# A change to a kernel

A Trainium2 kernel in raw Bass. Each change is traced through the code before it is run; then its result is given, and at the end why.

## The inputs

The reference program's inputs, by name, type and shape:

~~~text
L0_attn_x: float32 [4, 1024, 128]
L0_attn_Wq: float32 [128, 128]
L0_attn_bq: float32 [128]
L0_attn_Wk: float32 [128, 128]
L0_attn_bk: float32 [128]
L0_attn_Wv: float32 [128, 128]
L0_attn_bv: float32 [128]
L0_attn_Wo: float32 [128, 128]
L0_attn_bo: float32 [128]
L0_ffn_centroids: float32 [8, 128]
L0_ffn_ln_g: float32 [8, 128]
L0_ffn_ln_b: float32 [8, 128]
L0_ffn_W1: float32 [8, 128, 512]
L0_ffn_b1: float32 [8, 512]
L0_ffn_W2: float32 [8, 512, 128]
L0_ffn_b2: float32 [8, 128]
L1_attn_Wq: float32 [128, 1024]
L1_attn_Wk: float32 [128, 1024]
L1_attn_Wv: float32 [128, 1024]
L1_attn_Wproj: float32 [1024, 128]
L1_attn_q_rms_w: float32 [64]
L1_attn_k_rms_w: float32 [64]
L1_attn_omega: float32 [16]
L1_attn_u: float32 [16, 64]
L1_ffn_w1_w: float32 [512, 128]
L1_ffn_w1_s: float32 [512]
L1_ffn_w2_w: float32 [512, 128]
L1_ffn_w2_s: float32 [512]
L1_ffn_h1_w: float32 [512, 512]
L1_ffn_h1_s: float32 [512]
L1_ffn_h2_w: float32 [512, 512]
L1_ffn_h2_s: float32 [512]
L1_ffn_w3_w: float32 [128, 512]
L1_ffn_w3_s: float32 [128]
~~~

## The kernel

This version passes the check below. Parts that the changes do not touch are left out, as marked.

~~~python
from contextlib import ExitStack
from itertools import chain
import numpy as np
import concourse.bass as bass
from concourse import mybir
from concourse.alu_op_type import AluOpType as ALU
ACT = mybir.ActivationFunctionType
AX = mybir.AxisListType
F32 = mybir.dt.float32
F32R = mybir.dt.float32r
BF16 = mybir.dt.bfloat16
P = 128
BANK = 512
CHUNK = 512
TILES = CHUNK // P
# ... lines 16 to 20 left out
class Lane:
    def __init__(self, nc, engine, name, per):
        self.sem, self.engine, self.per, self.base, self.n = nc.alloc_semaphore(name), engine, per, per, 0
# ... lines 24 to 27 left out
    def did(self, instruction, k=1):
        instruction.then_inc(self.sem, k)
        self.n += k
        return self.n
    def need(self, engine, number):
        if not (isinstance(self.base, int) and self.base + number == 0):
            engine.wait_ge(self.sem, self.base + number)
def settle(*lanes):
    found, said = [x.n for x in lanes], [x.per for x in lanes]
# ... lines 37 to 39 left out
    for n, _ in enumerate(main):
# ... lines 41 to 45 left out
    for _ in side:
        pass
def barrier(nc):
    nc.all_engine_barrier()
def sbuf(nc, ctx, name, shape, dt=F32):
    return ctx.enter_context(nc.sbuf_tensor(name, shape, dt))
def attention(nc, ps, const, tag, qh, ql, kh, kl, extra, v_of, y_of, groups, heads, seq):
    NB = 4
    W = seq
    IT = seq // P
    HC = seq // BANK
    two = ql is not None and heads == 2
    wide = P // heads
    R = 4 * heads if heads > 2 else 12
    units = [(c, j) for c in range(HC) for j in range((c + 1) * BANK // P)]
    U = len(units) * heads
    assert U % R == 0 and HC == 2 and groups % NB == 0
    RING = 3
    rows = [(t, j0) for t in range(IT) for j0 in range(0, (t + 1) * P, BANK)]
    CH = len(rows) * heads
    assert CH % RING == 0 and U % RING == 0
    n_load = len(qh) + len(kh) + 1 + len(extra) + (len(ql) + len(kl) if two else 0)
    with ExitStack() as ctx:
        QA = [sbuf(nc, ctx, f"{tag}QA{b}", [P, heads, W], F32R) for b in range(NB)]
        KA = [sbuf(nc, ctx, f"{tag}KA{b}", [P, heads, W], F32R) for b in range(NB)]
        QB = [sbuf(nc, ctx, f"{tag}QB{b}", [P, heads, W], F32R) for b in range(NB)] if two else None
        KB = [sbuf(nc, ctx, f"{tag}KB{b}", [P, heads, W], F32R) for b in range(NB)] if two else None
        V = [sbuf(nc, ctx, f"{tag}V{b}", [P, IT, P]) for b in range(NB)]
        prob = sbuf(nc, ctx, f"{tag}prob", [P, R, BANK])
# ... lines 75 to 80 left out
        else:
            den = sbuf(nc, ctx, f"{tag}den", [P, BANK])
        rec = sbuf(nc, ctx, f"{tag}rec", [P, TILES * heads])
# ... lines 84 to 108 left out
        stored = [nc.alloc_semaphore(f"{tag}_stored{c}") for c in range(HC)]
# ... lines 110 to 121 left out
        def load(g, b, first=True, second=True):
            parts = []
            if first:
                parts += [(QA, r, s) for r, s in qh] + [(KA, r, s) for r, s in kh]
                if two:
                    parts += [(QB, r, s) for r, s in ql] + [(KB, r, s) for r, s in kl]
            if second:
                parts += [(KA if k else QA, r, s) for k, r, s in extra]
            for buf, (r0, r1), src in parts:
                nc.sync.dma_start(buf[b][r0:r1, :, :].bitcast(F32), src(g)).then_inc(ld[b], 16)
            if first:
                nc.sync.dma_start(V[b][:, :, :], v_of(g)).then_inc(ld[b], 16)
        def loaded(engine, r, b):
            engine.wait_ge(ld[b], (r + 1) * 16 * n_load)
        def maxima(g, r, b, h, t, j0):
# ... lines 137 to 145 left out
            diag = j1 == (t + 1) * P
# ... lines 147 to 155 left out
        def turn_maxima(g, b, ahead):
# ... lines 157 to 160 left out
            if ahead:
                nc.tensor.wait_ge(s1_free, (g + 1) * CH + RING + 1)
            nc.tensor.transpose(S1[0][0:heads * IT, 0:P], mx[:, b % 2, :, :].rearrange("p h t -> p (h t)"), const["ident"][:, :]).then_inc(t_full, 1)
            nc.vector.wait_ge(t_full, g + 1)
            nc.vector.tensor_scalar(negT[:, b, :], S1[0][0:heads * IT, 0:P], -1.0, None, ALU.mult).then_inc(neg_full, 1)
            nc.sync.wait_ge(neg_full, g + 2)
            nc.sync.dma_start(QA[b][MAXROW:MAXROW + 1, :, :].bitcast(F32), negT[:, b, :].bitcast(F32)).then_inc(row_full[b], 16)
# ... lines 168 to 170 left out
        def exponentials(g, r, b, u, h):
# ... lines 172 to 176 left out
            off = max(0, j * P - c * BANK)
            i0, i1 = c * BANK + off, (c + 1) * BANK
            s = S2[k % RING][:, off:BANK]
            diag = j * P >= c * BANK
# ... lines 181 to 186 left out
                last = nc.tensor.matmul(S2[k % RING][:, off:off + P], const["identb"][:, :], const["mask_ji_add"][:, :],
                                        start=False, stop=True)
            last.then_inc(s2_full, 1)
            if diag and not added:
                nc.vector.wait_ge(s2_full, n + 1)
                tile = s[:, 0:P]
                nc.vector.tensor_tensor(tile, tile, const["mask_ji"][:, :], ALU.min).then_inc(s2_masked, 1)
# ... lines 194 to 199 left out
            nc.scalar.activation(prob[:, k % R, off:BANK], s, ACT.Exp).then_inc(p_full, 1)
        def add_up(g, u, h):
            c, j = units[u]
            k = u * heads + h
            off = max(0, j * P - c * BANK)
            pool, total = nc.gpsimd, sums[:, c, h, :]
            if j == 0:
                if h == 0:
                    pool.wait_ge(d_turned, g * HC + c + 1)
                pool.wait_ge(p_full, g * U + k + 1 + RING)
                pool.tensor_tensor(total, prob[:, k % R, :], const["zero"][:, :], ALU.add).then_inc(summed, 1)
                return
            pool.wait_ge(p_full, g * U + k + 1 + RING)
            pool.wait_ge(summed, g * U + k + R - heads + 1)
            pool.tensor_tensor(total[:, off:BANK], total[:, off:BANK], prob[:, k % R, off:BANK], ALU.add).then_inc(summed, 1)
        def values(g, b, u):
            c, j = units[u]
            off = max(0, j * P - c * BANK)
            first, final = j == 0, u + 1 == len(units) or units[u + 1][0] != c
            if first:
                nc.tensor.wait_ge(o_done, g * HC + c + 1)
            nc.tensor.wait_ge(p_full, g * U + (u + 1) * heads + RING)
# ... lines 222 to 226 left out
        def copy_den(g, c):
# ... lines 228 to 231 left out
            nc.scalar.activation(den[:, :], O, ACT.Copy).then_inc(d_copied, 1)
        def turn_den(g, c):
            if two:
                nc.tensor.wait_ge(summed, g * U + sum(1 for x in units if x[0] <= c) * heads + R)
# ... lines 236 to 243 left out
                    last = nc.tensor.matmul(D[:, t * heads:(t + 1) * heads], den[:, t * P:(t + 1) * P], const["pick"][:, 0:heads],
                                            start=True, stop=True)
            last.then_inc(d_turned, 1)
            nc.vector.wait_ge(d_turned, g * HC + c + 1 + DA)
            nc.vector.reciprocal(rec[:, :], D[:, 0:TILES * heads]).then_inc(r_full, 1)
            nc.vector.wait_ge(r_full, (g * HC + c) * 2 + 1)
            nc.vector.tensor_copy(recw[:, :, :], rec[:, :].unsqueeze(2).to_broadcast([P, TILES * heads, wide])).then_inc(r_full, 1)
        def spread(g, c):
# ... lines 252 to 257 left out
            nc.scalar.activation(recb[:, :], D, ACT.Copy).then_inc(rb_copied, 1)
        def normalise(g, c):
            nc.vector.wait_ge(rb_copied, g * HC + c + 1)
            nc.vector.wait_ge(stored[c], (g + 1) * 16)
            nc.vector.tensor_tensor(oT[:, c, :], O, recb[:, :], ALU.mult).then_inc(o_done, 1)
            nc.sync.wait_ge(o_done, g * HC + c + 2)
            nc.sync.dma_start(y_of(g, c), oT[:, c, :]).then_inc(stored[c], 16)
# ... lines 265 to 321 left out
        def step(g, r, b, r1, r2, more, most):
            b1, b2 = (b + 1) % NB, (b + 2) % NB
            ahead = Maxima(g + 2, r2, b2, most, more)
# ... lines 325 to 330 left out
        for b in range(NB):
            n = n_zero = 0
            load(b, b, second=False)
            for buf, pos, engine, copy in ((QA, const["qpos"], nc.vector, nc.vector.tensor_copy), (KA, const["kpos"], nc.gpsimd, nc.scalar.copy)):
# ... lines 335 to 337 left out
                if not two:
                    engine.memset(buf[b][32:POS, :, :].bitcast(F32), 0.0).then_inc(setup[b], 1)
                    n += 1
                    for h in range(0, heads, 2):
                        nc.scalar.dma_start(buf[b][24:32, h:h + 2, :].bitcast(F32), const["zeros"].partition_broadcast(8)).then_inc(zeroed[b], 16)
# ... lines 343 to 348 left out
        Maxima(0, 0, 0, turn=False).give(1)
        ahead = Maxima(1, 0, 1)
# ... lines 351 to 360 left out
            step((body - 1) * NB + b, body - 1, b, body - 1, body - 1, b < 3, b < 2)
        for n in range(lag + 2):
            for action, of_before, x in plan(0, n):
                if of_before:
                    do(action, groups - 1, NB - 1, 1, x)
        for c in range(HC):
# ... lines 367 to 398 stand in the diff
    for kind, _, _ in order:
        freed.append(freed[-1] + (kind != "den"))
    def unit(g, u):
        return g * NU + u
    def added(g, u):
        return g * (NU - CH) + sum(1 for c, j in units[:u] if j)
    with ExitStack() as ctx:
        QA, KA, QB, KB = ([sbuf(nc, ctx, f"a1{n}{b}", [P, 2, S], F32R) for b in range(NB)] for n in ("QA", "KA", "QB", "KB"))
        V = [sbuf(nc, ctx, f"a1V{b}", [P, IT, P]) for b in range(NB)]
# ... lines 408 to 432 stand in the diff
            tok, dims = slice(n * S, n * S + S), slice(m * P, m * P + P)
            heads_of = lambda name, part: scr[name][part, dims, tok].rearrange("(h d) i -> d h i", d=dim)
            if x >= NB:
                nc.sync.wait_ge(valued, unit(x - NB, NU - 1) + 1)
            for buf, r0, src in ((KA, 0, heads_of("k1", 0)), (QA, 0, heads_of("q1", 0)),
                                 (KA, EXT, scr["g1"].rearrange("(a h) n -> a h n", a=4)[:, m * 2:m * 2 + 2, tok]),
                                 (KB, 0, heads_of("k1", 1)), (KB, dim, heads_of("k1", 0)),
                                 (QB, 0, heads_of("q1", 0)), (QB, dim, heads_of("q1", 1))):
                n_rows = src.shape[0]
                nc.sync.dma_start(buf[b][r0:r0 + n_rows, :, :].bitcast(F32), src).then_inc(loaded[b], 16)
            nc.sync.dma_start(V[b][:, :, :], scr["v1"][tok, dims].rearrange("(t p) n -> p t n", p=P)).then_inc(loaded[b], 16)
# ... lines 444 to 461 stand in the diff
                kind, x, k = order[d]
                b, bank = x % NB, SD[d % RING]
                if d >= RING:
                    if order[d - RING][0] == "den":
                        pe.wait_ge(den_kept, order[d - RING][1] + 1)
                    else:
                        pe.wait_ge(job_free, freed[d - RING + 1])
                if kind == "max":
                    h, t, j0 = rows[k]
                    j1 = min((t + 1) * P, j0 + BANK)
                    if k == 0:
                        pe.wait_ge(loaded[b], (x // NB + 1) * 16 * N_LOAD)
                        if x == 0:
                            pe.wait_ge(c_set, SETS)
                    last = pe.matmul(bank[:, 0:j1 - j0], QA[b][0:ROW, h, t * P:(t + 1) * P], KA[b][0:ROW, h, j0:j1], start=True, stop=True)
# ... lines 477 to 514 stand in the diff
                                     start=j == 0, stop=u == LAST[c])
                last.then_inc(valued, 1)
            for d in range(len(ahead)):
                job(d)
            d = len(ahead)
            for g, u in slots:
                if g < G:
                    scores(g, u)
# ... lines 523 to 529 stand in the diff
            c, j = units[u]
            return total[g % 2][c] if j == 0 else prob[added(g, u) % NP]
        def vector_program():
            dve = nc.vector
            def job(d):
                kind, x, k = order[d]
                bank = SD[d % RING]
                if kind == "den":
                    return
                dve.wait_ge(job_full, d + 1)
                if kind == "max":
                    h, t, j0 = rows[k]
                    w = min((t + 1) * P, j0 + BANK) - j0
                    if j0 + w == (t + 1) * P:
                        dve.memset(spare[:, d % RING:d % RING + 1], 0.0)
                        dve.tensor_tensor_reduce(bank[:, 0:w], bank[:, 0:w], const["mask_ij"][:, BANK - w:BANK], 1.0, LOWEST, ALU.add, ALU.max,
                                                 mx[:, x % 2, h, t:t + 1]).then_inc(job_free, 1)
                    else:
                        dve.tensor_reduce(mx2[:, x % 2, h, t - IT // 2:t - IT // 2 + 1], bank[:, 0:w], axis=AX.X, op=ALU.max).then_inc(job_free, 1)
                    if k == NM - 1:
# ... lines 550 to 631 stand in the diff
                for u, (c, j) in enumerate(units):
# ... lines 633 to 639 stand in the diff
                        pool.wait_ge(summed, added(g, u))
# ... lines 641 to 661 stand in the diff
    V.need(nc.vector, after)
    for t in range(TILES):
        V.did(nc.vector.bn_stats(stats[:, t, :], x[:, t, :]))
    V.need(nc.vector, V.n)
    nc.vector.memset(spare[:, 0:1], 0.0)
    for t in range(TILES):
# ... lines 668 to 686 left out
def turn(nc, T, A, src, bank, dst, ident):
    for t in range(TILES):
        last = nc.tensor.transpose(bank[:, t * P:(t + 1) * P], src[:, t, :], ident)
# ... lines 690 to 692 left out
def project0(nc, ps, const, ins, scr, tokens, heads):
# ... lines 694 to 696 left out
    with ExitStack() as ctx:
# ... lines 698 to 706 left out
        sem = lambda n: nc.alloc_semaphore(f"p0_{n}")
        w_in, x_in, stored = sem("w_in"), [sem("x_in0"), sem("x_in1")], [sem("stored0"), sem("stored1")]
        turned = sem("turned")
        xT_full = sem("xT_full")
        product = sem("product")
        qk_full = sem("qk_full")
        high_full = sem("high_full")
        v_full = sem("v_full")
        low_full = sem("low_full")
        scaled = sem("scaled")
# ... lines 717 to 720 left out
        def load(c, r, p):
            nc.sync.wait_ge(turned, c + 1)
            nc.sync.dma_start(x[:, p, :, :], ins["x"][bass.ds(c * CHUNK, CHUNK), :].rearrange("(t p) d -> p t d", p=P)).then_inc(x_in[p], 16)
        def transpose(c, r, p):
# ... lines 725 to 731 left out
            nc.scalar.activation(xT[:, p, :], ps[:, p, :], ACT.Copy).then_inc(xT_full, 1)
        def project(c, r, p):
# ... lines 734 to 740 left out
            nc.scalar.wait_ge(stored[p], (r + 1) * 16 * STORES)
# ... lines 742 to 745 left out
            for n in range(2):
                nc.scalar.wait_ge(qk_full, c * 2 + n + 3)
                nc.scalar.activation(high[:, p, n, :], full[:, p, n, :], ACT.Copy).then_inc(high_full, 1)
            nc.vector.wait_ge(stored[p], (r + 1) * 16 * STORES)
            for t in range(TILES):
                nc.vector.wait_ge(product, c * 6 + t + 15)
                nc.vector.tensor_tensor(v[:, p, t, :], ps[:, 4 + t, :], bv[:, :], ALU.add).then_inc(v_full, 1)
# ... lines 753 to 755 left out
        def store(c, r, p):
            at = bass.ds(c * CHUNK, CHUNK)
            nc.sync.wait_ge(v_full, c * 4 + 8)
            nc.sync.wait_ge(low_full, c * 2 + 6)
            nc.sync.dma_start(scr["v0"][at, :].rearrange("(t p) n -> p t n", p=P), v[:, p, :, :]).then_inc(stored[p], 16)
            for n, name in enumerate(("q0", "k0")):
                nc.sync.dma_start(scr[name][0, :, at], high[:, p, n, :].bitcast(F32)).then_inc(stored[p], 16)
                nc.sync.dma_start(scr[name][1, :, at], low[:, p, n, :].bitcast(F32)).then_inc(stored[p], 16)
# ... lines 764 to 771 left out
        nc.vector.tensor_scalar(bq[:, :], bq[:, :], scale, None, ALU.mult).then_inc(scaled, 1)
# ... lines 773 to 785 left out
        for p in range(2):
            nc.sync.wait_ge(stored[p], 16 * STORES * (chunks // 2 + 1))
        barrier(nc)
def middle(nc, ps, const, ins, scr, tokens, experts, hidden, heads, dim):
    PER = {"T": 77, "V": 143, "A": 79}
    KC = 4
    FC = hidden // P
    HD = heads * dim
    PAIRS = HD // P
    with ExitStack() as ctx:
# ... lines 796 to 807 left out
        G = sbuf(nc, ctx, "mG", [P, heads])
# ... lines 809 to 830 left out
        sem = lambda n: nc.alloc_semaphore(f"m_{n}")
        w_first, w_expert, w_rest, c_in, j_in = sem("w_first"), sem("w_expert"), sem("w_rest"), sem("c_in"), sem("j_in")
        out_x, out_g, out_v, out_qk = sem("out_x"), sem("out_g"), sem("out_v"), sem("out_qk")
        s0, s1 = sem("setup_v"), sem("setup_a")
# ... lines 835 to 894 left out
        def load(c, T, V, A):
            at = bass.ds(c * CHUNK, CHUNK)
            for lane in (T, V, A):
                lane.need(nc.sync, lane.n)
            nc.sync.dma_start(y[:, :, :], scr["y0"][:, at].rearrange("(k p) n -> p k n", p=P)).then_inc(c_in, 16)
            nc.sync.dma_start(x[:, :, :], ins["x"][at, :].rearrange("(t p) d -> p t d", p=P)).then_inc(c_in, 16)
# ... lines 901 to 1006 left out
        def ending(c, T, V, A):
# ... lines 1008 to 1010 left out
            nc.sync.dma_start(scr["x2"][bass.ds(c * CHUNK, CHUNK), :].rearrange("(t p) d -> p t d", p=P), x2[:, :, :]).then_inc(out_x, 16)
# ... lines 1012 to 1016 left out
        def after(c, T, V, A):
            at = bass.ds(c * CHUNK, CHUNK)
            V.need(nc.sync, V.n)
            nc.sync.dma_start(jpos[:, :], ins["jpos"][bass.ds(c, 1), :, :].rearrange("a p t -> (a p) t")).then_inc(j_in, 16)
# ... lines 1021 to 1029 left out
            def multiply(k):
                t, kind = items[k]
# ... lines 1032 to 1034 left out
                bank = 3 + k % 2 * 2
# ... lines 1036 to 1041 left out
                if kind == 2:
# ... lines 1043 to 1045 left out
                    nc.sync.dma_start(scr["v1"][at, :][t * P:(t + 1) * P, :], v[:, :]).then_inc(out_v, 16)
# ... lines 1047 to 1051 left out
            def reduce(k):
                t, kind = items[k]
# ... lines 1054 to 1060 left out
            def scale(k):
                t, kind = items[k]
# ... lines 1063 to 1076 left out
            def transpose(k, half):
                t, kind = items[k]
# ... lines 1079 to 1096 left out
                hi = A.did(nc.scalar.activation(high[:, kind, to, :], view, ACT.Copy, scale=wn[:, 0:1]))
# ... lines 1098 to 1125 left out
        def gates(c, T, V, A):
            at = bass.ds(c * CHUNK, CHUNK)
# ... lines 1128 to 1157 left out
            nc.sync.dma_start(scr["g1"][:, at], augT[:, :]).then_inc(out_g, 16)
# ... lines 1159 to 1188 left out
        barrier(nc)
        T, V, A = lanes("l", PER["T"], PER["V"], PER["A"])
# ... lines 1191 to 1199 left out
        barrier(nc)
        final_lanes = lanes("e", 0, 0, 0)
        step(steps - 1, *final_lanes, beside(steps - 1, *final_lanes, False), SIDE_YIELDS, False)
        for part in (ending, after, gates):
            at_once(part(steps - 1, *final_lanes))
        nc.sync.wait_ge(out_x, 16 * (steps + 1))
        nc.sync.wait_ge(out_g, 16 * (steps + 1))
# ... lines 1207 to 1215 stand in the diff
        h1, h2 = sbuf(nc, ctx, "fh1", [P, FC, hidden]), sbuf(nc, ctx, "fh2", [P, FC, hidden])
        w3, s3 = sbuf(nc, ctx, "fw3", [P, FC, P]), sbuf(nc, ctx, "fs3", [P, P])
# ... lines 1218 to 1223 stand in the diff
        stats, mv, rstd = sbuf(nc, ctx, "fst", [P, TILES, 6]), sbuf(nc, ctx, "fmv", [P, TILES, 2]), sbuf(nc, ctx, "frs", [P, TILES])
# ... lines 1225 to 1231 stand in the diff
        nc.sync.sem_inc(out, 16)
        ident = const["ident"][:, :]
        steps = tokens // CHUNK
        def tiled(view):
            return view.rearrange("p (t d) -> p t d", d=P)
        def load(c, T, V, A):
            at = bass.ds(c * CHUNK, CHUNK)
# ... lines 1239 to 1251 stand in the diff
                if t < TILES - 1:
                    yield
            pr = T.did(last)
            T.need(nc.vector, pr)
            V.did(nc.vector.tensor_tensor(r[:, :, :], tiled(ps[:, 6, :]), x[:, :, :], ALU.add))
            n3 = yield from layernorm(nc, V, A, r, x3n, stats, mv, rstd, eps, spare, V.n)
# ... lines 1258 to 1260 left out
            turn(nc, T, A, x3n, ps[:, 7, :], xTn, ident)
            yield
        def network(T, V, A):
            ring = []
            def bank():
# ... lines 1266 to 1306 left out
        def after(c, T, V, A):
# ... lines 1308 to 1324 left out
            nc.sync.dma_start(result[bass.ds(c * CHUNK, CHUNK), :].rearrange("(t p) d -> p t d", p=P), res[:, :, :]).then_inc(out, 16)
# ... lines 1326 to 1340 left out
        for _ in before(0, *first):
# ... lines 1342 to 1346 left out
        barrier(nc)
        T, V, A = lanes("l", PER["T"], PER["V"], PER["A"])
# ... lines 1349 to 1357 left out
        barrier(nc)
        final_lanes = lanes("e", 0, 0, 0)
        step(steps - 1, *final_lanes, True, False)
        for _ in after(steps - 1, *final_lanes):
            pass
        nc.sync.wait_ge(out, 16 * (steps + 1))
def build(nc, ins, result, B, S, upto=5):
    tokens = B * S
    H0, H1, DIM1 = 16, 16, 64
    D0 = P // H0
    ps = nc.alloc_psum_tensor("ps", [P, 8, BANK], F32)
    def scratch(name, shape):
        return nc.dram_tensor(name, shape, F32, kind="Internal").ap()
    scr = {"q0": scratch("s_q0", [2, P, tokens]), "k0": scratch("s_k0", [2, P, tokens]), "v0": scratch("s_v0", [tokens, 512]),
# ... lines 1372 to 1378 stand in the diff
            ("ones", [P, 1], F32), ("zero", [P, BANK], F32), ("pick", [P, 4], F32))}
        c_in, c_set = nc.alloc_semaphore("c_in"), nc.alloc_semaphore("c_set")
        with ExitStack() as tmp:
            mask, mask_add, zero = sbuf(nc, tmp, "c_mask", [P, P]), sbuf(nc, tmp, "c_mask_add", [P, P]), sbuf(nc, tmp, "c_zero0", [1, 4 * S])
            for d, s in ((const["ident"], ins["ident"]), (mask, ins["mask_ij"]), (mask_add, ins["mask_ji_add"]), (const["mask_ji"], ins["mask_ji"]), (const["pick"], ins["pick"])):
                nc.sync.dma_start(d[:, :], s).then_inc(c_in, 16)
            nc.vector.memset(const["mask_ij"][:, :], 0.0).then_inc(c_set, 1)
            nc.vector.memset(const["zero"][:, :], 0.0).then_inc(c_set, 1)
            nc.vector.memset(const["ones"][:, :], 1.0).then_inc(c_set, 1)
            nc.vector.memset(zero[:, :], 0.0).then_inc(c_set, 1)
            nc.vector.wait_ge(c_in, 80)
            nc.vector.tensor_copy(const["identb"][:, :], const["ident"][:, :]).then_inc(c_set, 1)
            nc.vector.tensor_copy(const["mask_ji_add"][:, :], mask_add[:, :]).then_inc(c_set, 1)
            nc.vector.wait_ge(c_set, 1)
            nc.vector.tensor_copy(const["mask_ij"][:, BANK - P:BANK], mask[:, :]).then_inc(c_set, 1)
            nc.sync.wait_ge(c_set, 7)
            nc.sync.dma_start(scr["zero"].rearrange("(a n) -> a n", a=1), zero[:, :]).then_inc(c_in, 16)
            nc.sync.wait_ge(c_in, 96)
            barrier(nc)
# ... lines 1398 to 1419 left out
        if upto >= 2:
            with ExitStack() as pos:
                p_in = nc.alloc_semaphore("a0_p_in")
                const["qpos"], const["kpos"] = sbuf(nc, pos, "c_qpos", [P, S]), sbuf(nc, pos, "c_kpos", [P, S])
                nc.sync.dma_start(const["qpos"][POS:P, :], ins["qpos"]).then_inc(p_in, 16)
                nc.sync.dma_start(const["kpos"][POS:P, :], ins["kpos0"]).then_inc(p_in, 16)
# ... lines 1426 to 1428 left out
                rows = [head_rows(scr["q0"], part, per, 4, D0) for part in range(2)]
                krows = [head_rows(scr["k0"], part, per, 4, D0) for part in range(2)]
                attention(nc, ps, const, "a0",
                          [((0, 8), rows[0]), ((8, 16), rows[0]), ((16, 24), rows[1])], None,
                          [((0, 8), krows[0]), ((8, 16), krows[1]), ((16, 24), krows[0])], None,
                          [(False, (MAXROW, MAXROW + 1), zeros_for(4))], values_of(scr["v0"], per), out_of(scr["y0"], per), B * per, 4, S)
        if upto >= 3:
            middle(nc, ps, const, ins, scr, tokens, 8, 512, H1, DIM1)
# ... lines 1437 to 1443 stand in the diff
    B, S, _ = x.shape
    E, _, F = a["L0_ffn_W1"].shape
    C = np.ascontiguousarray
    o = {"x": x.reshape(B * S, P)}
    o["wq0"], o["wk0"] = C(a["L0_attn_Wq"].T), C(a["L0_attn_Wk"].T)
    o["bq0"], o["bk0"] = a["L0_attn_bq"].reshape(P, 1), a["L0_attn_bk"].reshape(P, 1)
    wv = np.zeros((P, 16, 32), f)
    wv[:, :, 0:8] = a["L0_attn_Wv"].T.reshape(P, 16, 8)
    bv = np.zeros((16, 32), f)
    bv[:, 0:8] = a["L0_attn_bv"].reshape(16, 8)
    bv[:, 8] = 1.0
    o["wv0"], o["bv0"] = wv.reshape(P, 512), bv.reshape(512)
# ... lines 1456 to 1479 left out
    o["mask_ji_add"] = upper.T * f(MASKED)
    o["mask_ji"] = np.where(upper.T > 0, f(MASKED), -f(LOWEST))
    pos = np.arange(S, dtype=f) - f(S // 2)
    q = np.zeros((P - POS, S), f)
    q[0] = q[1] = -pos
    q[2] = q[3] = 1.0
    k0 = np.zeros((P - POS, S), f)
    k0[0], k0[2], k0[MAXROW - POS] = 1.0, pos, 1.0
    k1 = np.zeros((P - POS, S), f)
    k1[MAXROW - POS] = 1.0
    o["qpos"], o["kpos0"], o["kpos1"] = q, k0, k1
# ... lines 1491 to 1501 stand in the diff
    return o, B, S
def kernel(**inputs):
    import concourse.bacc as bacc
    from concourse.bass_utils import run_bass_kernel_spmd
    arrays, B, S = layout({k: np.asarray(v) for k, v in inputs.items()})
    nc = bacc.Bacc("TRN2", target_bir_lowering=False, num_devices=1)
    given, ins = {}, {}
    for name, a in arrays.items():
        given[f"in_{name}"] = np.ascontiguousarray(a)
        ins[name] = nc.dram_tensor(f"in_{name}", a.shape, mybir.dt.from_np(a.dtype), kind="ExternalInput").ap()
    result = nc.dram_tensor("out_0", (B * S, P), F32, kind="ExternalOutput").ap()
    build(nc, ins, result, B, S)
    r = run_bass_kernel_spmd(nc, [given], core_ids=[0])
    return r.results[0]["out_0"].reshape(B, S, P)
~~~

## The check

Each version is built for the chip and then run in the instruction-level simulator with its race detector on. The run must end, and the outputs must be finite and agree with the reference within bounds. A version can fail by a data race, a semaphore race, a deadlock, NaN or inf, wrong values, a read of memory that it has not written, or a refusal by the build. The simulator fills memory that was never written with NaN and refuses most reads of bytes that still belong to an earlier tile.

## Change 1, to the kernel above

~~~diff
--- before.py
+++ after.py
@@ -367,32 +367,30 @@
             nc.sync.wait_ge(stored[c], 16 * (groups + 1))
         barrier(nc)
 def attend_pairs(nc, ps, const, ins, scr, B, S, heads, dim):
-    NB, NP, RING, CH = 4, 4, 2, S // BANK
+    NB, NP, RING, NE, LAG, CH = 4, 5, 3, 3, 2, S // BANK
     PAIRS = heads // 2
     G, IT = B * PAIRS, S // P
-    EXT, ROW = 2 * dim // 2, 68
+    EXT, ROW = dim, 68
     units = [(c, j) for c in range(CH) for j in range((c + 1) * TILES)]
     NU = len(units)
-    LAST = {c: max(u for u, (cu, _) in enumerate(units) if cu == c) for c in range(CH)}
+    LAST = [TILES - 1, NU - 1]
     rows = [(h, t, j0) for h in range(2) for t in range(IT) for j0 in range(0, (t + 1) * P, BANK)]
     HALF, NM = NU // 2, len(rows)
-    share = [2, 3, 3, 2, 0, 2] + [2] * 6
+    share = [3, 2, 1, 1, 2, 3] + [2, 3, 3, 2, 1, 1]
     assert G % NB == 0 and sum(share[:HALF]) == NM // 2 == sum(share[HALF:])
     def jobs(g, u):
         found = []
-        if u == 4 and 0 < g <= G:
+        if u == 5 and 0 < g <= G:
             found.append(("den", g - 1, 0))
         if u == HALF and g + 1 < G:
             found.append(("turn", g + 1, 0))
-        if u in (2, 3) and g > 1:
-            found.append(("spread", g - 2, u - 2))
         x = g + 1 if u < HALF else g + 2
         if x < G and g < G:
             done = sum(share[:u]) if u < HALF else sum(share[HALF:u])
             found += [("max", x, (NM // 2 if u < HALF else 0) + done + k) for k in range(share[u])]
         return found
     ahead = [("max", 0, k) for k in range(NM)] + [("turn", 0, 0)] + [("max", 1, k) for k in range(NM // 2)]
-    slots = [(g, u) for g in range(G + 2) for u in range(NU) if g < G or u < NU]
+    slots = [(g, u) for g in range(G + 1) for u in range(NU) if g < G or u < HALF]
     order = ahead + [job for g, u in slots for job in jobs(g, u)]
     at = {job: d for d, job in enumerate(order)}
     freed = [0]
@@ -408,25 +406,22 @@
         prob = [sbuf(nc, ctx, f"a1prob{r}", [P, 2, BANK]) for r in range(NP)]
         total = [[sbuf(nc, ctx, f"a1sum{r}{c}", [P, 2, BANK]) for c in range(CH)] for r in range(2)]
         raw = [[sbuf(nc, ctx, f"a1raw{r}{c}", [P, BANK]) for c in range(CH)] for r in range(2)]
-        out = [sbuf(nc, ctx, f"a1out{c}", [P, BANK]) for c in range(CH)]
-        den, rec = sbuf(nc, ctx, "a1den", [P, BANK]), sbuf(nc, ctx, "a1rec", [P, BANK])
-        hi, parts = sbuf(nc, ctx, "a1hi", [P, BANK], F32R), sbuf(nc, ctx, "a1parts", [P, BANK], F32R)
+        den = [sbuf(nc, ctx, f"a1den{r}", [P, BANK]) for r in range(2)]
         ones = sbuf(nc, ctx, "a1ones", [P, 32])
-        pick = sbuf(nc, ctx, "a1pick", [P, CH, P], F32R)
-        odd = sbuf(nc, ctx, "a1odd", [P, 1])
         mx, mx2 = sbuf(nc, ctx, "a1mx", [P, 2, 2, IT]), sbuf(nc, ctx, "a1mx2", [P, 2, 2, IT // 2])
         neg = sbuf(nc, ctx, "a1neg", [2 * IT, 2, P], F32R)
         spare = sbuf(nc, ctx, "a1spare", [P, RING])
-        SD = [ps[:, r, :] for r in range(RING)]
-        SE = [ps[:, 2 + 2 * r:4 + 2 * r, :] for r in range(2)]
+        SE = [ps[:, r, :] for r in range(NE)]
+        SD = [ps[:, NE + r, :] for r in range(RING)]
         O = [ps[:, 6 + c, :] for c in range(CH)]
         sem = lambda n: nc.alloc_semaphore(f"a1_{n}")
         loaded = [sem(f"loaded{b}") for b in range(NB)]
         row_in = [sem(f"row_in{b}") for b in range(NB)]
-        stored = [sem(f"stored{c}") for c in range(CH)]
+        stored = [[sem(f"stored{r}{c}") for c in range(CH)] for r in range(2)]
+        den_out = [sem(f"den_out{r}") for r in range(2)]
         job_full, job_free = sem("job_full"), sem("job_free")
         scored, weighed, valued, summed = sem("scored"), sem("weighed"), sem("valued"), sem("summed")
-        o_kept, den_kept, rec_full, hi_full, parts_full = sem("o_kept"), sem("den_kept"), sem("rec_full"), sem("hi_full"), sem("parts_full")
+        o_kept, den_kept = sem("o_kept"), sem("den_kept")
         max_full, c_in, c_set = sem("max_full"), sem("c_in"), sem("c_set")
         def load(x):
             b, (n, m) = x % NB, divmod(x, PAIRS)
@@ -444,18 +439,30 @@
         N_LOAD = 8
         def store(x, c):
             n, m = divmod(x, PAIRS)
-            nc.sync.wait_ge(job_free, freed[at["spread", x, c] + 1])
-            nc.sync.dma_start(scr["y1"][m * P:m * P + P, n * S + c * BANK:n * S + c * BANK + BANK], out[c][:, :]).then_inc(stored[c], 16)
+            nc.sync.wait_ge(o_kept, x * CH + c + 1)
+            nc.sync.dma_start(scr["y1"][m * P:m * P + P, n * S + c * BANK:n * S + c * BANK + BANK], raw[x % 2][c][:, :]).then_inc(stored[x % 2][c], 16)
+        def store_den(x):
+            n, m = divmod(x, PAIRS)
+            nc.sync.wait_ge(den_kept, x + 1)
+            for h in range(2):
+                nc.sync.dma_start(scr["den"][2 * m + h, n * S:n * S + S].rearrange("(c i) -> c i", c=CH),
+                                  den[x % 2][64 * h:64 * h + 64:32, :]).then_inc(den_out[x % 2], 16)
         def sync_program():
             for x in range(NB):
                 load(x)
             for g, u in slots:
-                if u == 2 and 1 <= g and g - 1 + NB < G:
-                    load(g - 1 + NB)
-                if u in (2, 3) and g > 1:
-                    store(g - 2, u - 2)
-            for c in range(CH):
-                nc.sync.wait_ge(stored[c], 16 * G)
+                if u == 2 and 1 <= g:
+                    if g - 1 + NB < G:
+                        load(g - 1 + NB)
+                    store(g - 1, 1)
+                if u == HALF and g < G:
+                    store(g, 0)
+                if u == 5 and 0 < g:
+                    store_den(g - 1)
+            for r in range(2):
+                for c in range(CH):
+                    nc.sync.wait_ge(stored[r][c], 16 * (G // 2))
+                nc.sync.wait_ge(den_out[r], 32 * (G // 2))
         def tensor_program():
             pe = nc.tensor
             def job(d):
@@ -477,38 +484,36 @@
                 elif kind == "turn":
                     pe.wait_ge(max_full, x + 1)
                     last = pe.transpose(bank[0:2 * IT, 0:P], mx[:, x % 2, :, :].rearrange("p h t -> p (h t)"), const["ident"][:, :])
-                elif kind == "den":
+                else:
                     pe.wait_ge(summed, added(x + 1, 0))
-                    for c in range(CH):
-                        for h in range(2):
-                            r = 32 * (2 * c + h)
+                    for h in range(2):
+                        for c in range(CH):
+                            r = 64 * h + 32 * c
                             last = pe.matmul(bank[r:r + 32, :], ones[:, :], total[x % 2][c][:, h, :], start=True, stop=True)
-                else:
-                    pe.wait_ge(parts_full, x + 1)
-                    last = pe.matmul(bank[:, :], pick[:, k, :], parts[:, :], start=True, stop=True)
                 last.then_inc(job_full, 1)
             def scores(g, u):
                 (c, j), n, b = units[u], unit(g, u), g % NB
                 off = max(0, j * P - c * BANK)
                 if u == 0:
                     pe.wait_ge(row_in[b], (g // NB + 1) * 16)
-                if n >= 2:
-                    pe.wait_ge(weighed, n - 1)
                 diag = j * P >= c * BANK
+                keys, queries = slice(j * P, (j + 1) * P), slice(c * BANK + off, (c + 1) * BANK)
                 for h in range(2):
-                    s = SE[n % 2][:, h, off:BANK]
-                    keys, queries = slice(j * P, (j + 1) * P), slice(c * BANK + off, (c + 1) * BANK)
-                    pe.matmul(s, KA[b][0:ROW + 1, h, keys], QA[b][0:ROW + 1, h, queries], start=True, stop=False)
-                    last = pe.matmul(s, KB[b][:, h, keys], QB[b][:, h, queries], start=False, stop=not diag)
+                    e = 2 * n + h
+                    s = SE[e % NE]
+                    if e >= NE:
+                        pe.wait_ge(weighed, e - NE + 1)
+                    pe.matmul(s[:, off:BANK], KA[b][0:ROW + 1, h, keys], QA[b][0:ROW + 1, h, queries], start=True, stop=False)
+                    last = pe.matmul(s[:, off:BANK], KB[b][:, h, keys], QB[b][:, h, queries], start=False, stop=not diag)
                     if diag:
-                        last = pe.matmul(SE[n % 2][:, h, off:off + P], const["identb"][:, :], const["mask_ji_add"][:, :], start=False, stop=True)
-                last.then_inc(scored, 1)
+                        last = pe.matmul(s[:, off:off + P], const["identb"][:, :], const["mask_ji_add"][:, :], start=False, stop=True)
+                    last.then_inc(scored, 1)
             def values(g, u):
                 (c, j), n, b = units[u], unit(g, u), g % NB
                 off = max(0, j * P - c * BANK)
                 if j == 0 and g > 0:
                     pe.wait_ge(o_kept, (g - 1) * CH + c + 1)
-                pe.wait_ge(weighed, n + 1)
+                pe.wait_ge(weighed, 2 * n + 2)
                 p = weights_of(g, u)
                 for h in range(2):
                     last = pe.matmul(O[c][h * dim:(h + 1) * dim, off:BANK], V[b][:, j, h * dim:(h + 1) * dim], p[:, h, off:BANK],
@@ -523,7 +528,7 @@
                 for _ in jobs(g, u):
                     job(d)
                     d += 1
-                n = unit(g, u) - 2
+                n = unit(g, u) - LAG
                 if 0 <= n < G * NU:
                     values(*divmod(n, NU))
         def weights_of(g, u):
@@ -550,82 +555,57 @@
                         dve.wait_ge(job_free, freed[d + 1])
                         upper = mx[:, x % 2, :, IT // 2:IT]
                         dve.tensor_tensor(upper, upper, mx2[:, x % 2, :, :], ALU.max).then_inc(max_full, 1)
-                elif kind == "turn":
+                else:
                     dve.tensor_scalar(neg[:, x % 2, :], bank[0:2 * IT, 0:P], -1.0, None, ALU.mult).then_inc(job_free, 1)
-                else:
-                    dve.wait_ge(o_kept, x * CH + k + 1)
-                    if x:
-                        dve.wait_ge(stored[k], 16 * x)
-                    dve.tensor_tensor(out[k][:, :], bank[:, :], raw[x % 2][k][:, :], ALU.mult).then_inc(job_free, 1)
             dve.memset(ones[:, :], 1.0).then_inc(c_set, 1)
-            dve.wait_ge(c_in, 16 * 4)
+            dve.wait_ge(c_in, 16 * 2)
             for b in range(NB):
                 for h in range(2):
                     dve.tensor_copy(QA[b][EXT:ROW + 1, h, :], qpos[EXT:ROW + 1, :]).then_inc(c_set, 1)
-            dve.tensor_copy(pick[:, :, :], picks[:, :, :]).then_inc(c_set, 1)
-            for d in range(len(ahead)):
+            for d in range(len(order)):
                 job(d)
-            d = len(ahead)
-            for g, u in slots:
-                for _ in jobs(g, u):
-                    job(d)
-                    d += 1
-                if u in (5, 7, 9, 11) and 0 < g <= G:
-                    part = slice((u - 5) // 2 * P, (u - 5) // 2 * P + P)
-                    dve.wait_ge(den_kept, g)
-                    if g > 1:
-                        dve.wait_ge(parts_full, g - 1)
-                    dve.reciprocal(rec[:, part], den[:, part]).then_inc(rec_full, 1)
-                if u == 1 and g > 1:
-                    dve.wait_ge(hi_full, g - 1)
-                    if g > 2:
-                        dve.wait_ge(job_full, at["spread", g - 3, CH - 1] + 1)
-                    dve.scalar_tensor_tensor(parts[:, :], hi[:, :].bitcast(F32), odd[:, 0:1], rec[:, :], ALU.mult, ALU.add).then_inc(parts_full, 1)
         def scalar_program():
             act = nc.scalar
-            act.wait_ge(c_in, 16 * 4)
+            act.wait_ge(c_in, 16 * 2)
             for b in range(NB):
                 for h in range(2):
                     act.copy(KA[b][EXT:ROW + 1, h, :], kpos[EXT:ROW + 1, :]).then_inc(c_set, 1)
             def exponentials(g, u):
                 (c, j), n = units[u], unit(g, u)
                 off = max(0, j * P - c * BANK)
-                act.wait_ge(scored, n + 1)
                 if j == 0:
                     if g > 1:
                         act.wait_ge(job_full, at["den", g - 2, 0] + 1)
                 elif added(g, u) >= NP:
                     act.wait_ge(summed, added(g, u) - NP + 1)
                     act.wait_ge(valued, ring_unit[added(g, u) - NP] + 1)
-                act.activation(weights_of(g, u)[:, :, off:BANK], SE[n % 2][:, :, off:BANK], ACT.Exp).then_inc(weighed, 1)
+                for h in range(2):
+                    e = 2 * n + h
+                    act.wait_ge(scored, e + 1)
+                    act.activation(weights_of(g, u)[:, h, off:BANK], SE[e % NE][:, off:BANK], ACT.Exp).then_inc(weighed, 1)
             def row(x):
                 act.wait_ge(job_free, freed[at["turn", x, 0] + 1])
                 act.dma_start(QA[x % NB][ROW:ROW + 1, :, :].bitcast(F32), neg[:, x % 2, :].bitcast(F32)).then_inc(row_in[x % NB], 16)
             def keep(x, c):
                 act.wait_ge(valued, unit(x, LAST[c]) + 1)
                 if x > 1:
-                    act.wait_ge(job_free, freed[at["spread", x - 2, c] + 1])
+                    act.wait_ge(stored[x % 2][c], 16 * (x // 2))
                 act.activation(raw[x % 2][c][:, :], O[c], ACT.Copy).then_inc(o_kept, 1)
             row(0)
             for g, u in slots:
                 if g < G:
                     exponentials(g, u)
-                if u == 2 and 0 < g <= G:
+                if u == 2 and 0 < g:
                     keep(g - 1, 1)
                 if u == HALF and g < G:
                     keep(g, 0)
-                if u == 5 and 0 < g <= G:
+                if u == 5 and 0 < g:
                     act.wait_ge(job_full, at["den", g - 1, 0] + 1)
-                    if g > 1:
-                        act.wait_ge(rec_full, 4 * (g - 1))
-                    act.activation(den[:, :], SD[at["den", g - 1, 0] % RING], ACT.Copy).then_inc(den_kept, 1)
+                    if g > 2:
+                        act.wait_ge(den_out[(g - 1) % 2], 32 * ((g - 1) // 2))
+                    act.activation(den[(g - 1) % 2][:, :], SD[at["den", g - 1, 0] % RING], ACT.Copy).then_inc(den_kept, 1)
                 if u == 8 and g + 1 < G:
                     row(g + 1)
-                if u == 0 and g > 1:
-                    act.wait_ge(rec_full, 4 * (g - 1))
-                    if g > 2:
-                        act.wait_ge(parts_full, g - 2)
-                    act.activation(hi[:, :], rec[:, :], ACT.Copy).then_inc(hi_full, 1)
         def gpsimd_program():
             pool = nc.gpsimd
             for g in range(G):
@@ -633,7 +613,7 @@
                     if j == 0:
                         continue
                     off = max(0, j * P - c * BANK)
-                    pool.wait_ge(weighed, unit(g, u) + 1)
+                    pool.wait_ge(weighed, 2 * unit(g, u) + 2)
                     if j == 1:
                         pool.wait_ge(valued, unit(g, u - 1) + 1)
                     elif added(g, u):
@@ -641,21 +621,17 @@
                     t = total[g % 2][c][:, :, off:BANK]
                     pool.tensor_tensor(t, t, weights_of(g, u)[:, :, off:BANK], ALU.add).then_inc(summed, 1)
         ring_unit = [unit(g, u) for g in range(G) for u, (_, j) in enumerate(units) if j]
-        SETS = 1 + 2 * NB + 1 + 2 * NB
-        with ExitStack() as tmp:
-            qpos, kpos = prob_view(prob, 0), prob_view(prob, 1)
-            picks = total[0][0][:, 0, 0:CH * P].rearrange("p (c m) -> p c m", c=CH)
-            nc.sync.dma_start(qpos[EXT:P, :], ins["qpos"]).then_inc(c_in, 16)
-            nc.sync.dma_start(kpos[EXT:P, :], ins["kpos1"]).then_inc(c_in, 16)
-            nc.sync.dma_start(picks, ins["pick1"]).then_inc(c_in, 16)
-            nc.sync.dma_start(odd[:, :], ins["odd"]).then_inc(c_in, 16)
-            nc.sync.wait_ge(c_set, SETS)
-            sync_program()
-            tensor_program()
-            scalar_program()
-            vector_program()
-            gpsimd_program()
-            barrier(nc)
+        SETS = 1 + 2 * NB + 2 * NB
+        qpos, kpos = prob_view(prob, 0), prob_view(prob, 1)
+        nc.sync.dma_start(qpos[EXT:P, :], ins["qpos"]).then_inc(c_in, 16)
+        nc.sync.dma_start(kpos[EXT:P, :], ins["kpos1"]).then_inc(c_in, 16)
+        nc.sync.wait_ge(c_set, SETS)
+        sync_program()
+        tensor_program()
+        scalar_program()
+        vector_program()
+        gpsimd_program()
+        barrier(nc)
 def prob_view(prob, r):
     return prob[r][:, :, :].rearrange("p h n -> p (h n)")
 def layernorm(nc, V, A, x, out, stats, mv, rstd, eps, spare, after):
@@ -1207,9 +1183,9 @@
         nc.sync.wait_ge(out_v, 16 * (steps * TILES + 1))
         nc.sync.wait_ge(out_qk, 64 * (steps * TILES + 1))
         barrier(nc)
-def final(nc, ps, const, ins, scr, result, tokens, hidden, kc):
-    PER = {"T": 19, "V": 36, "A": 15}
-    FC = hidden // P
+def final(nc, ps, const, ins, scr, result, tokens, hidden, heads, dim):
+    PER = {"T": 19, "V": 36 + TILES, "A": 15}
+    FC, kc = hidden // P, heads * dim // P
     with ExitStack() as ctx:
         wp = sbuf(nc, ctx, "fwp", [P, kc, P])
         w1, w2 = sbuf(nc, ctx, "fw1", [P, hidden]), sbuf(nc, ctx, "fw2", [P, hidden])
@@ -1218,6 +1194,7 @@
         sc = sbuf(nc, ctx, "fsc", [P, 4, FC])
         eps, spare = sbuf(nc, ctx, "feps", [P, 1]), sbuf(nc, ctx, "fspare", [P, 1])
         y, x = sbuf(nc, ctx, "fy", [P, kc, CHUNK]), sbuf(nc, ctx, "fx", [P, TILES, P])
+        rec, whole = sbuf(nc, ctx, "frec", [P, kc, CHUNK]), sbuf(nc, ctx, "fwhole", [P, heads * tokens // P])
         r, x3n, x3, x3l, res = (sbuf(nc, ctx, f"f{n}", [P, TILES, P]) for n in ("r", "x3n", "x3", "x3l", "res"))
         xT, xTn = sbuf(nc, ctx, "fxT", [P, CHUNK]), sbuf(nc, ctx, "fxTn", [P, CHUNK])
         ha, hb, hc, hd = (sbuf(nc, ctx, f"f{n}", [P, FC, CHUNK]) for n in ("ha", "hb", "hc", "hd"))
@@ -1225,7 +1202,15 @@
         wp_in, w_in, c_in, out, s0 = (nc.alloc_semaphore(f"f_{n}") for n in ("wp_in", "w_in", "c_in", "out", "s0"))
         weights = [(w1[:, :], ins["fw1"]), (w2[:, :], ins["fw2"]), (sc[:, :, :], ins["fsc"]), (h1[:, :, :], ins["fh1"]),
                    (h2[:, :, :], ins["fh2"]), (w3[:, :, :], ins["fw3"]), (s3[:, :], ins["fs3"].partition_broadcast(P))]
+        den_in, rec_set, rec_out = (nc.alloc_semaphore(f"f_{n}") for n in ("den_in", "rec_set", "rec_out"))
+        flat = lambda name: scr[name].rearrange("h (a n) -> (h a) n", a=P // heads)
+        nc.sync.dma_start(whole[:, :], flat("den")).then_inc(den_in, 16)
         nc.sync.dma_start(wp[:, :, :], ins["wproj"]).then_inc(wp_in, 16)
+        nc.vector.wait_ge(den_in, 16)
+        nc.vector.reciprocal(whole[:, :], whole[:, :]).then_inc(rec_set, 1)
+        nc.sync.wait_ge(rec_set, 1)
+        nc.sync.dma_start(flat("rec"), whole[:, :]).then_inc(rec_out, 16)
+        nc.sync.wait_ge(rec_out, 16)
         nc.tensor.wait_ge(wp_in, 16)
         nc.vector.memset(eps[:, :], EPS).then_inc(s0, 1)
         nc.scalar.wait_ge(s0, 1)
@@ -1239,13 +1224,18 @@
             for lane in (T, V, A):
                 lane.need(nc.sync, lane.n)
             nc.sync.dma_start(y[:, :, :], scr["y1"][:, at].rearrange("(k p) n -> p k n", p=P)).then_inc(c_in, 16)
+            for h in range(P // dim):
+                rows = scr["rec"].rearrange("(k h) n -> h k n", h=P // dim)[h, :, at]
+                nc.sync.dma_start(rec[h * dim:(h + 1) * dim, :, :], rows.partition_broadcast(dim)).then_inc(c_in, 16)
             nc.sync.dma_start(x[:, :, :], scr["x2"][at, :].rearrange("(t p) d -> p t d", p=P)).then_inc(c_in, 16)
         def before(c, T, V, A):
             V.need(nc.tensor, V.n)
             A.need(nc.tensor, A.n)
-            nc.tensor.wait_ge(c_in, c * 32 + 32)
-            nc.vector.wait_ge(c_in, c * 32 + 32)
+            nc.vector.wait_ge(c_in, c * 64 + 64)
             for t in range(TILES):
+                part = y[:, :, t * P:(t + 1) * P]
+                n = V.did(nc.vector.tensor_tensor(part, part, rec[:, :, t * P:(t + 1) * P], ALU.mult))
+                V.need(nc.tensor, n)
                 for k in range(kc):
                     last = nc.tensor.matmul(ps[:, 6, t * P:(t + 1) * P], y[:, k, t * P:(t + 1) * P], wp[:, k, :],
                                             start=k == 0, stop=k == kc - 1)
@@ -1372,7 +1362,8 @@
            "y0": scratch("s_y0", [512, tokens]), "x2": scratch("s_x2", [tokens, P]), "ku": scratch("s_ku", [H1, DIM1]),
            "q1": scratch("s_q1", [2, H1 * DIM1, tokens]), "k1": scratch("s_k1", [2, H1 * DIM1, tokens]),
            "v1": scratch("s_v1", [tokens, H1 * DIM1]), "g1": scratch("s_g1", [4 * H1, tokens]),
-           "y1": scratch("s_y1", [H1 * DIM1, tokens]), "zero": scratch("s_zero", [4 * S])}
+           "y1": scratch("s_y1", [H1 * DIM1, tokens]), "zero": scratch("s_zero", [4 * S]),
+           "den": scratch("s_den", [H1, tokens]), "rec": scratch("s_rec", [H1, tokens])}
     with ExitStack() as ctx:
         const = {n: sbuf(nc, ctx, f"c_{n}", s, d) for n, s, d in (
             ("ident", [P, P], F32), ("identb", [P, P], BF16), ("mask_ji_add", [P, P], BF16), ("mask_ij", [P, BANK], BF16), ("mask_ji", [P, P], F32),
@@ -1437,7 +1428,7 @@
         if upto >= 4:
             attend_pairs(nc, ps, const, ins, scr, B, S, H1, DIM1)
         if upto >= 5:
-            final(nc, ps, const, ins, scr, result, tokens, 512, H1 * DIM1 // P)
+            final(nc, ps, const, ins, scr, result, tokens, 512, H1, DIM1)
 def layout(a):
     f = np.float32
     x = a["L0_attn_x"]
@@ -1491,11 +1482,6 @@
     o["jpos"] = C(np.tile(pos, B).reshape(B * S // CHUNK, TILES, P).transpose(0, 2, 1))
     o["slopes"] = np.array([2.0 ** (-(n + 1) / 2) for n in range(16)], f)
     o["iota"] = np.tile(np.arange(E, dtype=f) - E, (TILES, 1))
-    o["pick1"] = np.zeros((P, 2, P), f)
-    for c in range(2):
-        for h in range(2):
-            o["pick1"][32 * (2 * c + h):32 * (2 * c + h) + 2, c, 64 * h:64 * h + 64] = 1.0
-    o["odd"] = -(np.arange(P) % 2).astype(f).reshape(P, 1)
     o["pick"] = np.zeros((P, 4), f)
     for n in range(4):
         o["pick"][32 * n + 8, n] = 1.0
~~~

### Trace

1. The diff, hunk by hunk.
- `attend_pairs` constants: NP 4→5, RING 2→3, new NE=3 and LAG=2, new `share`; "spread" jobs go, "den" moves to u=5, `slots` ends at (G, HALF-1).
- Buffers: `out`, `rec`, `hi`, `parts`, `pick`, `odd` go; `den` doubles. SE becomes banks 0-2 (one head each), SD banks 3-5, O stays 6-7. `stored` becomes 2×2, `den_out` is new.
- Sync: stores unnormalised `raw` to y1 and `den` rows to DRAM.
- Tensor: den rows at 64h+32c, `scored` and `weighed` count heads.
- Vector, scalar, pool: spread and reciprocal code goes; SETS and `c_in` shrink.
- `final`: `whole`, `rec`, three semaphores, reciprocal through DRAM, a multiply on `y`, PER V +4, `c_in` at 64 per chunk.
- `build`/`layout`: scratch `den`, `rec`; inputs `pick1`, `odd` go.

2. Constants. `HC == 2` in `attention` gives S=1024, so IT=8, CH=2, NU=12, HALF=6. Units 0..3 are c=0 and 4..11 are c=1, so `LAST = [TILES - 1, NU - 1]` = [3, 11] is right. Each head has 4+8=12 rows, so NM=24; 3+2+1+1+2+3=12 and 2+3+3+2+1+1=12 satisfy the assert. `EXT = dim` is 64, the old value.

3. Space per partition. Q/K: 16×8 KiB=128; V 16; prob 5×4=20; total 16; raw 8; den 4: 192 KiB. The small tiles add about 1.4 KiB and the constants about 4.6, near 198 KiB. The Trainium skill's SBUF page gives about 208 KiB usable. In `final` the visible tiles with the constants come to about 111 KiB including `rec` at 16 KiB, plus `whole` at 512·B bytes. Both fit.

4. Score banks. Does PE overwrite a bank ACT is reading? For e=2n+h, PE waits `weighed, e - NE + 1`. At e=3 that is 1: exp 0 is done and bank 0 is free. For middle unit n=20, h=1, e=41 it waits 39, which completes exp 38, the previous user of bank 2. ACT waits `scored, e + 1` and the increment sits on the last matmul of that head. SD and O use other banks, so the score matmuls do not meet the work on SD and O in one.

5. Does this wait cycle with `prob`? Scores(n, h=1) need exp of (n-1, h=0). That exp needs `valued` for the added unit five earlier, at most unit n-6, while PE has already issued values up to n-3. Pool's sum for that old unit needs only its weights, the j=0 read and earlier sums. No cycle. Values wait `2 * n + 2` and pool waits `2 * unit(g, u) + 2`: both heads.

6. `total` reuse. At j=0 and g>1 ACT waits for `job_full` of den(g-2). That job waited `summed, added(x + 1, 0)` = 10(x+1), all sums of the pair, and PE's values reads of j=0 precede it. The first pool add waits `valued` for j=0. For g=0 and 1 the buffers are fresh.

7. Job ring. At slot (g,5) the order is den(g-1), then three maxima. The third lands on den's bank and PE waits `den_kept, g`. Can ACT reach the copy? In its slot 5 it does exponentials(g,5), whose scores PE issued before the jobs. The index is 10g+3, minus 5 = 10g-2, unit 10 of pair g-1, already valued. Then it waits `job_full` for den and, for g>2, `den_out[(g - 1) % 2]` ≥ 32*((g-1)//2). At g=3 that is 32, filled by the two DMAs of `store_den(0)` issued at sync slot (1,5). That closes. The other ring waits use `freed[d - RING + 1]`, and `spare` has RING=3 columns.

8. O banks. Values (g,0) run at PE slot (g,2) and need `o_kept` 2g-1, from keep(g-1,0) at ACT slot (g-1,6). Values (g,4) run at (g,6) and need 2g, from keep(g-1,1) at ACT (g,2). keep(g-1,1) needs values (g-1,11), issued at PE (g,1). keep(g,0) needs values (g,3), issued at PE (g,5) after the den jobs, which ACT serves before slot 6. No cycle.

9. `raw`. keep(2,0) waits `stored[0][0]` ≥ 16, store(0,0). `store` waits `x * CH + c + 1`; keeps run (0,0),(0,1),(1,0)..., giving 1,2,3. Only one store per semaphore is outstanding; for `den_out` two are, but only multiples of 32 are awaited, so partial increments do not satisfy a wait. The DMA page's warning about shared semaphores is met.

10. Last trips. g=G has u=0..5: u=0,1 give values for the last two units, u=2 keep and store (G-1,1), u=5 den and its store. Each `stored[r][c]` gets G/2 increments of 16, each `den_out[r]` G/2 of 32. The final waits match. DVE's `range(len(order))` covers every job; PE's slots cover the same list.

11. Removed waits. `neg` has no direct wait before reuse: turn(x) at PE (x-1,6) follows scores(x-2,0), which waited `row_in` for x-2. For `mx`, the first maximum of x comes after turn(x-2). SETS = 1+8+8 = 17 matches one ones memset, eight DVE copies, eight ACT copies. `c_in` 32 matches two DMAs. PE's wait on SETS orders the prob views against the first exp, and sync waits SETS before loading KA rows 64..67.

12. den layout. Outputs start at 0,32,64,96, separate quadrants; the PSUM page makes groups in different quadrants independent. All 128 rows are written before ACT copies them. `den[...][64 * h:64 * h + 64:32, :]` takes partitions 64h and 64h+32, c=0 and c=1. Is the stepped partition legal for DMA? The step is in dim 0, which the DMA page says carries the partition; its ban concerns later dims. The destination is [2,512] in row 2m+h, so shape and order agree.

13. `final` reciprocal. `flat` views [16,tokens] as [128,tokens/8], matching `whole`. DRAM den was awaited in full before the earlier barrier. DVE waits `den_in`, sync waits `rec_set`, and the loads follow `rec_out` 16. Every head and token was written. The rowwise maximum is subtracted, so the sums should be positive and near or above 1.

14. `rec` rows. `"(k h) n -> h k n"` picks head 2k+h, broadcast to partitions 64h..64h+63; `y` has (k p) with p=64h+d. These agree. The source repeats elements, which the DMA page allows.

15. Counts in `final`. Four DMAs make 64; DVE waits c*64+64. PE's own wait is gone: does it read raw `y`? `V.need(nc.tensor, n)` follows each multiply with its own number. The next load waits every lane. Four more `V.did` match `36 + TILES`. The loop scaffolding is left out, but it uses `PER["V"]`, and PE and DVE order follows the emission order.

16. Engines and operands: the multiply is SBUF fp32 on DVE, in place with identical patterns; ACT reads single PSUM banks; pool touches SBUF only. Semaphores grow by four net; the whole total cannot be formed from the printed lines.

17. Weighing: no fault is found. The riskiest access is the new den bank inside the three-deep ring, closed by `pe.wait_ge(den_kept, order[d - RING][1] + 1)`; next is PE's read of `y`, closed by `V.need(nc.tensor, n)`. Remaining doubt lies in the stepped DMA slice and the unseen loop code. The forecast is a pass.

Verdict before the run: it passes the check (chance of passing: 85 in 100).

### Result

The version passed the check.

## Why change 1 passed

A near version failed with a semaphore race:

~~~text
SemaphoreRace: Activation (I-26509) waits for semaphore $178 a1_stored0 >= 16, which can be met by SP (I-19923) (incremented it to 16) and also by SP (I-19939) (incremented it to 32): on hardware the wait may pass after either.
~~~

From that version to this one (the hunks that bear on the fault; one other is left out):

~~~diff
--- before.py
+++ after.py
@@ -418,8 +418,9 @@
         loaded = [sem(f"loaded{b}") for b in range(NB)]
         row_in = [sem(f"row_in{b}") for b in range(NB)]
-        stored = [sem(f"stored{c}") for c in range(CH)]
+        stored = [[sem(f"stored{r}{c}") for c in range(CH)] for r in range(2)]
+        den_out = [sem(f"den_out{r}") for r in range(2)]
         job_full, job_free = sem("job_full"), sem("job_free")
         scored, weighed, valued, summed = sem("scored"), sem("weighed"), sem("valued"), sem("summed")
-        o_kept, den_kept, den_out = sem("o_kept"), sem("den_kept"), sem("den_out")
+        o_kept, den_kept = sem("o_kept"), sem("den_kept")
         max_full, c_in, c_set = sem("max_full"), sem("c_in"), sem("c_set")
         def load(x):
@@ -440,5 +441,5 @@
             n, m = divmod(x, PAIRS)
             nc.sync.wait_ge(o_kept, x * CH + c + 1)
-            nc.sync.dma_start(scr["y1"][m * P:m * P + P, n * S + c * BANK:n * S + c * BANK + BANK], raw[x % 2][c][:, :]).then_inc(stored[c], 16)
+            nc.sync.dma_start(scr["y1"][m * P:m * P + P, n * S + c * BANK:n * S + c * BANK + BANK], raw[x % 2][c][:, :]).then_inc(stored[x % 2][c], 16)
         def store_den(x):
             n, m = divmod(x, PAIRS)
@@ -446,5 +447,5 @@
             for h in range(2):
                 nc.sync.dma_start(scr["den"][2 * m + h, n * S:n * S + S].rearrange("(c i) -> c i", c=CH),
-                                  den[x % 2][64 * h:64 * h + 64:32, :]).then_inc(den_out, 16)
+                                  den[x % 2][64 * h:64 * h + 64:32, :]).then_inc(den_out[x % 2], 16)
         def sync_program():
             for x in range(NB):
@@ -588,5 +590,5 @@
                 act.wait_ge(valued, unit(x, LAST[c]) + 1)
                 if x > 1:
-                    act.wait_ge(stored[c], 16 * (x - 1))
+                    act.wait_ge(stored[x % 2][c], 16 * (x // 2))
                 act.activation(raw[x % 2][c][:, :], O[c], ACT.Copy).then_inc(o_kept, 1)
             row(0)
@@ -601,5 +603,5 @@
                     act.wait_ge(job_full, at["den", g - 1, 0] + 1)
                     if g > 2:
-                        act.wait_ge(den_out, 32 * (g - 2))
+                        act.wait_ge(den_out[(g - 1) % 2], 32 * ((g - 1) // 2))
                     act.activation(den[(g - 1) % 2][:, :], SD[at["den", g - 1, 0] % RING], ACT.Copy).then_inc(den_kept, 1)
                 if u == 8 and g + 1 < G:
~~~

The easiest place to break is the reuse of `raw` and `den` while DMAs still read them. `raw[x % 2][c]` is rewritten two pairs later, by `keep(x + 2, c)`.

The near version kept one semaphore per c and waited `stored[c], 16 * (x - 1)`. At `keep(2, 0)` that is 16. By then `store(1, 0)` may be issued too, since sync waits only for `o_kept` 3. The message names this: `a1_stored0 >= 16` can be met by SP I-19923 (to 16) and also by SP I-19939 (to 32), the first two stores on that semaphore, `store(0, 0)` and `store(1, 0)`. The Trainium skill's DMA page gives the reason: engines finish independently, so two DMAs in flight on one semaphore can fill the count together.

Here `stored[x % 2][c]` with `16 * (x // 2)` separates them. `store(2, 0)` adds to the same semaphore as `store(0, 0)`, but sync first waits `o_kept` 5, which `keep(2, 0)` gives only after its wait for 16. So one store at a time is outstanding.

`den_out[(g - 1) % 2]` works alike: both DMAs of a pair are needed for 32, and the next two on it wait for `den_kept`, which follows that wait. The near version's `den_out >= 32 * (g - 2)` had the same shape; the message does not name it (not run separately).

The trace in hindsight. The forecast was right. Step 9 decided it, with step 7 for the `den_out` value: `stored[0][0]` at 16, keeps numbered 1, 2, 3, one store outstanding per semaphore. Step 9 stated this without spelling out that `store(2, 0)` waits for `o_kept` 5 behind `keep(2, 0)`. The closing step ranked the den bank and PE's read of `y` as riskiest, while the near run points at the semaphores of step 9.

The result settles, for the simulator, the stepped `den` slice and the loop code of `final`, the doubts left in step 17. Step 15 leaned on left-out loop lines, step 13 guessed the size of the sums, and step 16 could not total the semaphores. A simulator pass settles none of this on a chip.

To carry over. When a change lets DMAs store from double-buffered tiles, check that a DMA whose increment a wait on the completion semaphore does not count is issued only after that wait has passed, or after the increments that the wait counts have arrived; one semaphore per buffer, with the refill behind that wait, gives this.
